# A change to a kernel

A Trainium2 kernel in Tile for eight cores. Each change is traced through the code before it is run; then its result is given, and at the end why.

## The inputs

From the reference program:

~~~python
kernel_name = 'mk_adaln_d1_jaxref_r4_b07c2d'
_drawn_inputs = setup_float32
def setup_float32(seed: int=0):
    np.random.seed(seed)
    _w = jnp.asarray
    def _L0_attn_setup():
        import jax, jax.numpy as jnp
        import numpy as np
        B, P, D = (8, 256, 256)
        H, N = (16, 64)
        key = jax.random.key(0)
        k1, k2, k3 = jax.random.split(key, 3)
        inputs = jax.random.normal(k1, (B, P, D), dtype=jnp.float32)
        w_qkv = jax.random.normal(k2, (H, 3, D, N), dtype=jnp.float32) * 0.05
        w_o = jax.random.normal(k3, (N * H, D), dtype=jnp.float32) * 0.05
        return {'inputs': inputs, 'w_qkv': w_qkv, 'w_o': w_o}
    _L0_attn_in = _L0_attn_setup()
    def _L0_ffn_setup():
        import jax, jax.numpy as jnp
        import numpy as np
        B, S, HID, DFF, E, K = (4, 512, 256, 1024, 8, 512)
        key = jax.random.key(0)
        ks = jax.random.split(key, 4)
        sc_h = 1.0 / np.sqrt(HID)
        sc_f = 1.0 / np.sqrt(DFF)
        return {'x': jax.random.normal(ks[0], (B, S, HID), jnp.float32), 'router_w': jax.random.normal(ks[1], (HID, E), jnp.float32) * sc_h, 'router_b': jnp.zeros((E,), jnp.float32), 'w1': jax.random.normal(ks[2], (E, HID, DFF), jnp.float32) * sc_h, 'b1': jnp.zeros((E, DFF), jnp.float32), 'w2': jax.random.normal(ks[3], (E, DFF, HID), jnp.float32) * sc_f, 'b2': jnp.zeros((E, HID), jnp.float32)}
    _L0_ffn_in = _L0_ffn_setup()
    _L0_c = _w((lambda *s: np.random.randn(*s).astype(np.float32) * 0.05)(8, 256))
    _L0_wmod = _w((lambda *s: np.random.randn(*s).astype(np.float32) * 0.05)(256, 6 * 256) * 256 ** (-0.5))
    _d = {'L0_attn_inputs': _L0_attn_in['inputs'], 'L0_attn_w_qkv': _L0_attn_in['w_qkv'], 'L0_attn_w_o': _L0_attn_in['w_o'], 'L0_ffn_router_w': _L0_ffn_in['router_w'], 'L0_ffn_router_b': _L0_ffn_in['router_b'], 'L0_ffn_w1': _L0_ffn_in['w1'], 'L0_ffn_b1': _L0_ffn_in['b1'], 'L0_ffn_w2': _L0_ffn_in['w2'], 'L0_ffn_b2': _L0_ffn_in['b2'], 'L0_c': _L0_c, 'L0_wmod': _L0_wmod}
    _x0 = _d['L0_attn_inputs']
    _d['L0_attn_inputs'] = jax.random.normal(jax.random.fold_in(jax.random.key(0), 1), (8, 1024, 256), dtype=_x0.dtype)
    del _x0
    return _d
def setup_float32(seed=0):
    import zlib
    import numpy as np
    out = dict(_drawn_inputs(seed))
    spreads = {'L0_ffn_router_b': (0.0, 2.0), 'L0_ffn_b1': (0.0, 2.0), 'L0_ffn_b2': (0.0, 2.0)}
    factors = {'L0_attn_w_qkv': 3.036, 'L0_attn_w_o': 3.014}
    for name, (base, spread) in spreads.items():
        noise = np.random.default_rng([zlib.crc32(name.encode()), seed]).standard_normal(out[name].shape)
        drawn = base * np.exp(spread * noise) if base else spread * noise
        out[name] = jnp.asarray(drawn.astype(out[name].dtype))
    for name, factor in factors.items():
        out[name] = (out[name] * factor).astype(out[name].dtype)
    return out
def setup_inputs():
    return {k: jnp.asarray(v).astype(jnp.bfloat16) for k, v in setup_float32(0).items()}
~~~

## The kernel

This version passes the check below. Parts that the changes do not touch are left out, as marked.

~~~python
import numpy as np
import concourse.bass as bass
import concourse.tile as tile
from concourse import mybir
# ... lines 5 to 10 stand in the diff
GROUPS = [list(range(8))]
MESH = ("core_a", "core_b", "hbm")
D = 256
T = 1024
NT = T // 128
H = 16
N = 64
E = 8
# ... lines 19 to 29 left out
def kernel(tc, ins, outs):
# ... lines 31 to 39 left out
    b2_d = ins["L0_ffn_b2"]
# ... lines 41 to 44 left out
    with ExitStack() as st:
        cpool = st.enter_context(tc.tile_pool(name="const", bufs=1))
        wpool = st.enter_context(tc.tile_pool(name="w", bufs=1))
        work = st.enter_context(tc.tile_pool(name="work", bufs=2))
        ph1 = ExitStack()
        kvp = st.enter_context(tc.tile_pool(name="kv", bufs=1))
        apool = ph1.enter_context(tc.tile_pool(name="attn", bufs=1))
        ptp = ph1.enter_context(tc.tile_pool(name="pt", bufs=8))
        pap = ph1.enter_context(tc.tile_pool(name="pa", bufs=5))
        qtp = ph1.enter_context(tc.tile_pool(name="qt", bufs=4))
        awk = ph1.enter_context(tc.tile_pool(name="awk", bufs=2))
        ps_s = ph1.enter_context(tc.tile_pool(name="ps_s", bufs=3, space=bass.MemoryType.PSUM))
        ps_a = ph1.enter_context(tc.tile_pool(name="ps_a", bufs=1, space=bass.MemoryType.PSUM))
# ... lines 58 to 76 left out
        def load_wq(h0, h1):
            nc.sync.dma_start(out=wq_sb[:, h0:h1].rearrange("p h a n -> p (h a) n"), in_=wqv[:, 3 * h0:3 * h1, :])
# ... lines 79 to 88 left out
        nc.sync.dma_start(out=rb_sb[:], in_=rb_d.rearrange("(o e) -> o e", o=1).broadcast_to([128, E]))
        b1_sb = wpool.tile([128, E, 8], BF16, name="b1_sb")
        b1f = wpool.tile([128, E, 8], F32, name="b1f")
        b2_sb = wpool.tile([128, D], BF16, name="b2_sb")
        nc.sync.dma_start(out=b1_sb[:], in_=b1_d.rearrange("e (p q) -> p e q", q=8))
# ... lines 94 to 96 left out
        w2_sb = wpool.tile([128, E, 8, D], BF16, name="w2_sb")
        for e in range(E):
            nc.sync.dma_start(out=w2_sb[:, e], in_=w2_d[e].rearrange("(p q) d -> p q d", q=8))
        iota_i = cpool.tile([128, 128], I32, name="iota_i")
        iota_p = cpool.tile([128, 1], I32, name="iota_p")
        iota_pf = cpool.tile([128, 1], F32, name="iota_pf")
        iota_b = cpool.tile([128, 128], BF16, name="iota_b")
        ident = cpool.tile([128, 128], BF16, name="ident")
# ... lines 105 to 112 left out
        def silu_c1():
            nc.gpsimd.tensor_copy(c32[:], c_sb[:])
            nc.scalar.activation(sg[:], c32[:], AF.Exp, scale=-1.0)
            nc.gpsimd.tensor_scalar(out=sg[:], in0=sg[:], scalar1=1.0, scalar2=None, op0=ALU.add)
        def silu_c2():
            nc.vector.reciprocal(sg[:], sg[:])
            nc.gpsimd.tensor_tensor(out=sc[:], in0=sg[:], in1=c32[:], op=ALU.mult)
# ... lines 120 to 125 left out
        def mod_columns(b0):
            mps = ps_s.tile([128, 4, 3], F32, name="mps", tag="sps")
# ... lines 128 to 135 left out
        def mod_gate(b, g):
            gps = ps_s.tile([128, D], F32, name="gps", tag="sps")
# ... lines 138 to 144 left out
            nc.vector.tensor_scalar(out=sgn, in0=gps[:], scalar1=0.0, scalar2=2.0, op0=ALU.is_ge, op1=ALU.mult)
            nc.vector.scalar_tensor_tensor(out=g[:], in0=sgn, scalar=-1.0, in1=gps[:], op0=ALU.add, op1=ALU.mult)
# ... lines 147 to 149 left out
        gb = cpool.tile([128, D], F32, name="gb")
# ... lines 151 to 159 left out
        va = kvp.tile([128, NT, H * N], BF16, name="va")
# ... lines 161 to 192 left out
        def proj_half(pr, a, qh, dst, eng=None, ring=False):
# ... lines 194 to 203 left out
            else:
                nc.scalar.copy(dst, pp[:])
        def f_k(pr, qh):
            proj_half(pr, 1, qh, KT[:, pr, qh * 512:(qh + 1) * 512])
        def f_q(pr, qh, eng=None):
            q = qtp.tile([128, 512], BF16, name="qt")
            proj_half(pr, 0, qh, q[:], eng, eng is not None)
            QT[(pr, qh)] = q
        def f_v(g, tp, eng=None):
            vps = (ps_a.tile([128, 2, 4, 64], F32, name="vps", tag="fl") if g else
                   ps_s.tile([128, 2, 4, 64], F32, name="vps", tag="sps"))
# ... lines 215 to 221 left out
            dst = va[:, 2 * tp:2 * tp + 2, 256 * g:256 * g + 256]
            if eng is None:
                with tc.high_priority():
                    nc.vector.tensor_copy(dst, vps[:].rearrange("p t h n -> p t (h n)"))
            else:
                nc.scalar.copy(dst, vps[:].rearrange("p t h n -> p t (h n)"))
# ... lines 228 to 232 left out
        def row_sums(u, half):
            if half == 0:
                accs[u].append(ps_a.tile([128, 512], F32, name="lsum", tag="fl"))
# ... lines 236 to 240 left out
        def scores(cell):
# ... lines 242 to 244 left out
            for kt in (2 * c, 2 * c + 1):
                sps = ps_s.tile([128, 2, 512], F32, name="sps", tag="sps")
                for hd in range(2):
                    p0 = hd * 64
                    nc.tensor.matmul(sps[:, hd, :], lhsT=KT[p0:p0 + 64, pr, kt * 128:(kt + 1) * 128],
                                     rhs=q[p0:p0 + 64, :], start=True, stop=True)
                pt = ptp.tile([128, 2, 512], BF16, name="pt")
                nc.scalar.activation(pt[:], sps[:], AF.Exp, scale=0.125)
                pts[(u, kt)] = pt
        def pair_sum(cell):
            u, c = cell
            if u < 15 or c < 2:
                pa = pap.tile([128, 2, 512], BF16, name="pa")
                eng = nc.vector if c % 2 else nc.gpsimd
                eng.tensor_tensor(out=pa[:], in0=pts[(u, 2 * c)][:], in1=pts[(u, 2 * c + 1)][:], op=ALU.add)
                pas[(u, c)] = pa
        def av(cell):
# ... lines 262 to 271 left out
            if u == 15 and c >= 2:
                if c == 2:
                    accs[u].append(ps_a.tile([128, 512], F32, name="lsum", tag="fl"))
# ... lines 275 to 284 left out
            for kt in (k0, k1):
                for i in range(4):
                    nc.tensor.matmul(acc[32 * i:32 * i + 32, :],
                                     lhsT=va[:, kt, pr * 128 + 32 * i:pr * 128 + 32 * i + 32],
# ... lines 289 to 301 left out
        def finish_sums(u):
            lts[u] = awk.tile([128, 512], F32, name="lt", bufs=1)
            nc.vector.transpose(lts[u][:], accs[u][1][:])
        rls = {}
        def finish_rec(u):
            ltc = lts[u][:].rearrange("p (b c) -> p b c", c=32)
            for h2 in range(2):
                for r in range(2):
                    d = 64 * h2 + 32 * r
                    nc.vector.tensor_tensor(out=lall[d:d + 32, u, :], in0=ltc[64 * h2:64 * h2 + 32, :, 0],
                                            in1=ltc[64 * h2 + 32:64 * h2 + 64, :, 0], op=ALU.add)
            rls[u] = awk.tile([128, 16], F32, name="rl")
            nc.vector.reciprocal(rls[u][:], lall[:, u, :])
        def finish_unit(u):
            pr, qh = units[u]
            acc = accs.pop(u)[0]
            rl = rls.pop(u)
            last = u == 15
            if not last:
                o_sb = osb.pop(u)
            rb = awk.tile([128, 512], F32, name="rb")
            if last:
                for k in range(2):
                    nc.vector.transpose(rb[:, 256 * k:256 * k + 256].rearrange("p (b c) -> p b c", c=32),
                                        rl[:, 8 * k:8 * k + 8].unsqueeze(2).broadcast_to([128, 8, 32]))
                    nc.vector.tensor_tensor(out=cT[:, pr, qh * 512 + 256 * k:qh * 512 + 256 * k + 256],
                                            in0=acc[:, 256 * k:256 * k + 256], in1=rb[:, 256 * k:256 * k + 256],
                                            op=ALU.mult)
                return
            nc.vector.transpose(rb[:].rearrange("p (b c) -> p b c", c=32),
                                rl[:].unsqueeze(2).broadcast_to([128, 16, 32]))
            nc.gpsimd.tensor_tensor(out=cT[:, pr, qh * 512:(qh + 1) * 512], in0=o_sb[:], in1=rb[:], op=ALU.mult)
        n2 = cpool.tile([128, NT, D], BF16, name="n2")
        sco = cpool.tile([128, E, NT], F32, name="sco")
        rbf = cpool.tile([128, E], F32, name="rbf")
        mv2 = cpool.tile([128, NT, 2], F32, name="mv2")
        rs2 = cpool.tile([128, NT], F32, name="rs2")
        def f_wog(prs):
            for pr in prs:
# ... lines 341 to 352 stand in the diff
            nc.gpsimd.tensor_copy(spw[:], sp[:].unsqueeze(3).broadcast_to([128, 2, 3, 128]))
            nc.vector.tensor_scalar(out=triu[:], in0=iota_b[:], scalar1=iota_pf[:], scalar2=None, op0=ALU.is_gt)
            for k, (shift, nb) in enumerate(SHIFTS):
                nc.vector.tensor_scalar(out=jsall[:, k, :], in0=iota_i[:, 0:16], scalar1=shift, scalar2=None,
                                        op0=ALU.logical_shift_left)
        wp2 = cpool.tile([128, 2, 2, E], BF16, name="wp2")
        sw2 = cpool.tile([128, 2, 2, E], BF16, name="sw2")
# ... lines 360 to 364 left out
        def f_wp():
            t1 = work.tile([128, 2, E], F32, name="wpf")
            nc.vector.tensor_tensor(out=t1[:], in0=rw_sb[:], in1=modc[:, 4, :].unsqueeze(2).broadcast_to([128, 2, E]),
                                    op=ALU.mult)
            split(wp2, t1)
            t2 = work.tile([128, 2, E], F32, name="wpf2")
            nc.vector.tensor_tensor(out=t2[:], in0=rw_sb[:], in1=modc[:, 3, :].unsqueeze(2).broadcast_to([128, 2, E]),
                                    op=ALU.mult)
            split(sw2, t2)
        def f_cst():
            cps = ps_s.tile([128, 2, 2, E], F32, name="cstp", tag="sps")
            for k, src in enumerate((wp2, sw2)):
                for j in range(2):
                    nc.tensor.matmul(cps[:, k].rearrange("p a e -> p (a e)"), lhsT=ones[:],
                                     rhs=src[:, j].rearrange("p a e -> p (a e)"), start=(j == 0), stop=(j == 1))
            ct = work.tile([128, 2, 2, E], F32, name="cstt")
            nc.vector.tensor_copy(ct[:], cps[:])
            nc.vector.tensor_tensor(out=cst[:], in0=ct[:, :, 0], in1=ct[:, :, 1], op=ALU.add)
            nc.vector.tensor_tensor(out=cst[:, 1], in0=cst[:, 1], in1=rbf[:], op=ALU.add)
# ... lines 384 to 386 left out
        def f_xt(j):
            tp = ps_s.tile([128, T], BF16, name="xtp", tag="sps")
            for t in range(NT):
                nc.tensor.transpose(tp[:, t * 128:(t + 1) * 128], x_sb[:, t, j:D:2], ident[:])
            xT[j] = half_n2(j)
            nc.vector.tensor_copy(xT[j], tp[:])
        def f_xw():
            xp = ps_s.tile([128, NT, 2, E], F32, name="xwp", tag="sps")
# ... lines 395 to 399 left out
            nc.vector.tensor_tensor(out=xw[:], in0=xw[:], in1=xp[:, :, 1], op=ALU.add)
# ... lines 401 to 403 left out
        def f_wot(j):
            tp = ps_s.tile([128, 8, 128], BF16, name="wtp", tag="sps")
            for pr in range(8):
                nc.tensor.transpose(tp[:, pr, :], wo_sb[:, pr, j:D:2], ident[:])
            woT[j] = half_n2(j).rearrange("p (c k) -> p c k", c=8)
            nc.vector.tensor_copy(woT[j], tp[:])
        def f_wow():
            wp = ps_s.tile([128, 8, 2, E], F32, name="wowp", tag="sps")
# ... lines 412 to 415 left out
            ws = awk.tile([128, 8, E], F32, name="ws", bufs=1)
            nc.vector.tensor_copy(ws[:], wp[:, :, 0])
            nc.vector.tensor_tensor(out=ws[:], in0=ws[:], in1=wp[:, :, 1], op=ALU.add)
            nc.vector.tensor_copy(wo_sb[:, :, D:D + E], ws[:])
            nc.vector.tensor_tensor(out=wo_sb[:, :, D + E:], in0=ws[:], in1=wo_sb[:, :, D:D + E], op=ALU.subtract)
        def x_mm(yps, t):
            for i in range(4):
                nc.tensor.matmul(yps[32 * i:32 * i + 32], lhsT=ident[:, 32 * i:32 * i + 32], rhs=x_sb[:, t, :],
# ... lines 424 to 430 left out
        def out_fin(yps, t):
            nc.vector.tensor_tensor(out=x2[:, t, :], in0=yps[:, 0:D], in1=x_sb[:, t, 0:D], op=ALU.add)
            ln_stats(x2[:, t, :], mv2[:, t, :])
            nc.vector.tensor_tensor(out=xr[:, t, :], in0=yps[:, D:D + E], in1=xw[:, t, :], op=ALU.add)
            nc.vector.tensor_tensor(out=xr[:, t, :], in0=xr[:, t, :], in1=yps[:, D + E:], op=ALU.add)
        def f_out(t):
            yps = ps_s.tile([128, D + 2 * E], F32, name="yps", tag="sps")
            out_mm(yps[:], t, range(8))
            out_fin(yps[:], t)
        def f_router(mid=None):
            ln_rstd(mv2[:], rs2[:])
            lg = work.tile([128, NT, E], F32, name="lg", bufs=1)
            nc.vector.tensor_tensor(out=lg[:], in0=mv2[:, :, 0:1].broadcast_to([128, NT, E]),
                                    in1=cst[:, 0].unsqueeze(1).broadcast_to([128, NT, E]), op=ALU.mult)
            nc.vector.tensor_tensor(out=lg[:], in0=xr[:], in1=lg[:], op=ALU.subtract)
            nc.vector.tensor_tensor(out=lg[:], in0=lg[:], in1=rs2[:].unsqueeze(2).broadcast_to([128, NT, E]),
                                    op=ALU.mult)
            nc.vector.tensor_tensor(out=lg[:], in0=lg[:], in1=cst[:, 1].unsqueeze(1).broadcast_to([128, NT, E]),
                                    op=ALU.add)
            if mid:
                mid()
            mx = work.tile([128, NT], F32, name="mx", bufs=1)
            nc.vector.reduce_max(mx[:], lg[:], axis=AX.X)
            nc.vector.tensor_tensor(out=lg[:], in0=lg[:], in1=mx[:].unsqueeze(2).broadcast_to([128, NT, E]),
                                    op=ALU.subtract)
            nc.scalar.activation(lg[:], lg[:], AF.Exp)
            sm = work.tile([128, NT], F32, name="sm", bufs=1)
            nc.vector.reduce_sum(sm[:], lg[:], axis=AX.X)
            nc.vector.reciprocal(sm[:], sm[:])
            nc.vector.tensor_tensor(out=sco[:].rearrange("p e t -> p t e"), in0=lg[:],
                                    in1=sm[:].unsqueeze(2).broadcast_to([128, NT, E]), op=ALU.mult)
        def f_n2(t0, n):
            for t in range(t0, t0 + n):
                nc.gpsimd.tensor_scalar(out=n2[:, t, :], in0=x2[:, t, :], scalar1=mv2[:, t, 0:1],
                                        scalar2=rs2[:, t:t + 1], op0=ALU.subtract, op1=ALU.mult)
        okb = cpool.tile([128, 17], BF16, name="okb")
        def row_sums_ok():
            src = lall[:, 0:15].rearrange("p u q -> p (u q)")
            ok1 = work.tile([128, 240], F32, name="ok1", bufs=1)
            nc.vector.tensor_scalar(out=ok1[:], in0=src, scalar1=L_MIN, scalar2=None, op0=ALU.is_ge)
            nc.vector.scalar_tensor_tensor(out=ok1[:], in0=src, scalar=L_MAX, in1=ok1[:],
                                           op0=ALU.is_le, op1=ALU.mult)
            with nc.allow_low_precision("counts up to 240 are exact"):
                nc.vector.reduce_sum(okb[:, 16:17], ok1[:], axis=AX.X)
        def row_sums_ok_last():
            ok2 = work.tile([128, 2, 16], F32, name="ok2", bufs=1)
            nc.gpsimd.tensor_scalar(out=ok2[:, 0], in0=lall[:, 15], scalar1=L_MIN, scalar2=None, op0=ALU.is_ge)
            nc.gpsimd.tensor_scalar(out=ok2[:, 1], in0=lall[:, 15], scalar1=L_MAX, scalar2=None, op0=ALU.is_le)
            nc.gpsimd.tensor_tensor(out=okb[:, 0:16], in0=ok2[:, 0], in1=ok2[:, 1], op=ALU.mult)
        def count_ok():
            op = ps_a.tile([128, 17], F32, name="acc")
            nc.tensor.matmul(op[:], lhsT=ones[:], rhs=okb[:], start=True, stop=True)
            tot = work.tile([128, 1], F32, name="oktot", bufs=1)
            ok3 = work.tile([128, 17], F32, name="ok3", bufs=1)
            nc.scalar.activation(ok3[:], op[:], AF.Identity, accum_out=tot[:])
            return tot
        def attention_bad(tot):
            bad = work.tile([128, 1], I32, name="bad", bufs=1)
            nc.vector.tensor_scalar(out=bad[:], in0=tot[:], scalar1=128 * 256 - 0.5, scalar2=None, op0=ALU.is_lt)
            return bad
        def attention_true_max():
            with tc.For_i(0, 8) as i:
                kst = awk.tile([128, T], BF16, name="o_sb")
                vst = awk.tile([128, NT, 128], BF16, name="o_sb")
                wst = awk.tile([128, 2, 128], BF16, name="wst", bufs=1)
                qst = half_n2(0)
                cst_ = half_n2(1)
                nc.vector.tensor_copy(kst[:], KT[:, bass.ds(i, 1), :].rearrange("p o t -> p (o t)"))
                nc.vector.tensor_copy(vst[:], va[:, :, bass.ds(i * 128, 128)])
                nc.vector.tensor_copy(wst[:], wq_sb[:, bass.ds(i * 2, 2), 0, :])
# ... lines 501 to 508 left out
                with tc.For_i(0, NT) as qt:
                    qq = awk.tile([128, 128], BF16, name="qq", bufs=1)
                    nc.vector.tensor_copy(qq[:], qst[:, bass.ds(qt * 128, 128)])
                    oc = ps_a.tile([128, 128], F32, name="acc")
                    for hd in range(2):
                        p0 = 64 * hd
                        sp_ = ps_s.tile([128, T], F32, name="sps", tag="sps")
# ... lines 516 to 518 left out
                        nm = work.tile([128, 1], F32, name="nm")
                        nc.vector.reduce_max(nm[:], sp_[:], axis=AX.X)
                        nc.vector.tensor_scalar(out=nm[:], in0=nm[:], scalar1=-0.125, scalar2=None, op0=ALU.mult)
                        pt = ptp.tile([128, T], BF16, name="pt")
                        l_ = work.tile([128, 1], F32, name="l_")
                        nc.scalar.activation(pt[:], sp_[:], AF.Exp, bias=nm[:], scale=0.125, accum_out=l_[:])
                        nc.vector.reciprocal(l_[:], l_[:])
                        nc.vector.tensor_scalar(out=pt[:], in0=pt[:], scalar1=l_[:], scalar2=None, op0=ALU.mult)
                        tp = ps_s.tile([128, T], BF16, name="tp", tag="sps")
                        for kt in range(NT):
                            nc.tensor.transpose(tp[:, kt * 128:(kt + 1) * 128], pt[:, kt * 128:(kt + 1) * 128], ident[:])
                        pT = ptp.tile([128, T], BF16, name="pt")
                        nc.scalar.copy(pT[:], tp[:])
# ... lines 532 to 535 left out
                    nc.vector.tensor_copy(cst_[:, bass.ds(qt * 128, 128)], oc[:])
                nc.vector.tensor_copy(cT[:, bass.ds(i, 1), :].rearrange("p o t -> p (o t)"), cst_)
            with tc.For_i(0, NT) as t:
                ct = awk.tile([128, 8, 128], BF16, name="o_sb")
                nc.vector.tensor_copy(ct[:], cT[:, :, bass.ds(t * 128, 128)])
                yps = ps_s.tile([128, D + 2 * E], F32, name="yps", tag="sps")
# ... lines 542 to 544 left out
                nc.vector.tensor_copy(xt, x_sb[:, bass.ds(t, 1), 0:D].rearrange("p o d -> p (o d)"))
                nc.vector.tensor_tensor(out=xt, in0=xt, in1=yps[:, 0:D], op=ALU.add)
                nc.vector.tensor_copy(x2[:, bass.ds(t, 1), :].rearrange("p o d -> p (o d)"), xt)
                mvt = work.tile([128, 2], F32, name="mvt")
                ln_stats(xt, mvt[:])
                nc.vector.tensor_copy(mv2[:, bass.ds(t, 1), :].rearrange("p o d -> p (o d)"), mvt[:])
                xrt = work.tile([128, E], F32, name="xrt")
                nc.vector.tensor_copy(xrt[:], xw[:, bass.ds(t, 1), :].rearrange("p o d -> p (o d)"))
                nc.vector.tensor_tensor(out=xrt[:], in0=xrt[:], in1=yps[:, D:D + E], op=ALU.add)
                nc.vector.tensor_tensor(out=xrt[:], in0=xrt[:], in1=yps[:, D + E:], op=ALU.add)
                nc.vector.tensor_copy(xr[:, bass.ds(t, 1), :].rearrange("p o d -> p (o d)"), xrt[:])
            f_router()
        ALLENG = {mybir.EngineType.PE, mybir.EngineType.DVE, mybir.EngineType.Activation, mybir.EngineType.Pool}
        fill = {i: [] for i in range(64)}
# ... lines 559 to 562 left out
        fill[0] += [later_half]
        fill[1] += [lambda: f_k(0, 1), lambda: f_v(0, 2), lambda: f_v(0, 3)]
        fill[10] += [lambda: f_js()]
        due = []
        for u, (pr, qh) in enumerate(units):
            if u:
                due.append((4 * u - 2, need("q", pr, qh)))
# ... lines 570 to 573 left out
        due.sort(key=lambda d: d[0])
        slot = 1
        for d, (f, a) in due:
            slot = max(slot + 1, d - 8)
            assert slot <= d, (slot, d, f, a)
            fill[slot].append(lambda f=f, a=a: f(*a))
        fill[16] += [lambda: mod_gate(2, ga)]
        fill[20] += [lambda: mod_columns(3)]
# ... lines 582 to 589 stand in the diff
        fill[41] += [lambda: f_wow()]
        fill[43] += [lambda: f_xt(0)]
        fill[45] += [lambda: f_xt(1)]
        fill[47] += [lambda: f_xw()]
        for t in range(4):
            fill[52 + 2 * t] += [lambda t=t: f_out(t)]
        def prewarm(n):
            wt = ps_s.tile([128, 128], F32, name="wt", tag="sps")
            for k in range(n):
                nc.tensor.matmul(wt[:], lhsT=ones[:], rhs=ones[:], start=True, stop=True)
        with tc.manual_schedule(engines=ALLENG):
# ... lines 601 to 603 left out
            nc.gpsimd.tensor_copy(iota_b[:], iota_i[:])
            nc.gpsimd.tensor_copy(iota_pf[:], iota_p[:])
            prewarm(44)
            nc.vector.memset(b2_sb[:], 0.0)
            nc.vector.tensor_scalar(out=ident[:], in0=iota_b[:], scalar1=iota_pf[:], scalar2=None, op0=ALU.is_equal)
# ... lines 609 to 619 left out
            prewarm(4)
            ln1_ev(0, tps)
            f_q(0, 0, nc.scalar)
            ln1_stats((6, 7))
            ln1_rstd(1)
            f_k(0, 0)
            f_v(0, 0, nc.scalar)
            f_v(0, 1, nc.scalar)
# ... lines 628 to 634 stand in the diff
                    f()
                if i + 1 < 64:
                    scores(cells[i + 1])
                pair_sum(cells[i])
                if cells[i][1] == 2 and i > 4:
                    finish_unit(cells[i][0] - 1)
                av(cells[i])
                if cells[i][1] == 0 and i:
# ... lines 643 to 645 left out
                if i == 62:
                    yp = {}
                    for t in (4, 5):
                        yp[t] = ps_s.tile([128, D + 2 * E], F32, name="yps", tag="sps")
                        x_mm(yp[t][:], t)
                        out_mm(yp[t][:], t, range(6), True)
                if i == 63:
                    for t in (4, 5):
                        out_mm(yp[t][:], t, (6,), True)
            yp[6] = ps_s.tile([128, D + 2 * E], F32, name="yps", tag="sps")
            yp[7] = ps_a.tile([128, D + 2 * E], F32, name="yps7", tag="fl")
            for t in (6, 7):
                x_mm(yp[t][:], t)
                out_mm(yp[t][:], t, range(7), True)
        with tc.manual_schedule(engines=ALLENG):
            row_sums_ok_last()
            for t in range(4, 8):
                out_mm(yp[t][:], t, (7,), True)
                stt = work.tile([128, 6], F32, name="bnst", bufs=4)
                nc.vector.bn_stats(stt[:], yp[t][:, 0:D])
                nc.vector.reduce_sum(xr[:, t, :], yp[t][:, D:D + 2 * E].rearrange("p (a e) -> p e a", a=2), axis=AX.X)
                nc.vector.bn_aggr(mv2[:, t, :], stt[:])
                nc.scalar.copy(x2[:, t, :], yp[t][:, 0:D])
            tot = count_ok()
            bad = []
            f_router(lambda: bad.append(attention_bad(tot)))
            (bad,) = bad
        badv = nc.values_load(bad[0:1, 0:1], min_val=0, max_val=1)
        with tc.If(badv > 0, preferred_fallthrough_block=False):
            attention_true_max()
        ph1.close()
        ovf = st.enter_context(tc.tile_pool(name="ovf", bufs=1))
        ps_m = st.enter_context(tc.tile_pool(name="ps_m", bufs=7, space=bass.MemoryType.PSUM))
        bpool = st.enter_context(tc.tile_pool(name="moe", bufs=1))
# ... lines 680 to 696 stand in the diff
                th = work.tile([128, nb], F32, name=f"thr{nb}")
                nc.vector.tensor_tensor(out=th[:].bitcast(I32), in0=js,
                                        in1=prefix[:].bitcast(I32).broadcast_to([128, nb]), op=ALU.bitwise_or)
                thr = th[:]
            fill()
            mk = work.tile([128, 16, 64], BF16, name="mk", bufs=1)
            nc.vector.tensor_tensor(out=mk[:, 0:nb], in0=rall.unsqueeze(1).broadcast_to([128, nb, 64]),
                                    in1=thr.unsqueeze(2).broadcast_to([128, nb, 64]), op=ALU.is_ge)
            fill()
            return mk, thr, nb
        def search_cnt(mk, thr, nb):
            cps = ps_m.tile([128, nb, 4], F32, name="cps", tag="cps", bufs=1)
            for k in range(16):
                nc.tensor.matmul(cps[:], lhsT=ones[:], rhs=mk[:, 0:nb, 4 * k:4 * k + 4], start=(k == 0), stop=(k == 15))
            return cps, thr, nb
        def search_b(cps, thr, nb, fill=nothing):
            cnt = work.tile([128, nb], F32, name=f"cnt{nb}")
            nc.vector.reduce_sum(cnt[:], cps[:], axis=AX.X)
            fill()
            sel = work.tile([128, nb], F32, name=f"sel{nb}")
            nc.vector.scalar_tensor_tensor(out=sel[:], in0=cnt[:], scalar=KSEL - 0.5, in1=thr,
                                           op0=ALU.is_ge, op1=ALU.mult)
            fill()
            p2 = work.tile([128, 1], F32, name="prefix", bufs=3)
            nc.vector.reduce_max(p2[:], sel[:], axis=AX.X)
            fill()
            return p2
        def warm(n):
            wt = ps_m.tile([128, 512], F32, name="wt", tag="m")
            for k in range(n):
                nc.tensor.matmul(wt[:], lhsT=ident[:], rhs=w1_sb[:, 0, 0, 0:512], start=True, stop=True)
        def share(prefix, name):
            thrs = cpool.tile([128, 8, 1], F32, name="thrs" + name)
            myt = cpool.tile([128, 1], F32, name="myt" + name)
            nc.vector.tensor_copy(myt[:], prefix[:])
# ... lines 732 to 737 stand in the diff
            prefix = search_b(*pend)
        thrc = share(prefix, "c")
        rounds = SHIFTS[3:]
        mkp = search_mk(prefix, *rounds.pop(0))
        mask = cpool.tile([128, E, NT], BF16, name="mask")
        nc.vector.tensor_tensor(out=mask[:], in0=sco[:], in1=thrc, op=ALU.is_ge)
        pps = ps_m.tile([128, E, NT], F32, name="pps", tag="m")
        nc.tensor.matmul(pps[:], lhsT=triu[:], rhs=mask[:], start=True, stop=False, skip_group_check=True)
        for s in range(1, NT):
            nc.tensor.matmul(pps[:, :, s:], lhsT=ones[:], rhs=mask[:, :, :NT - s], start=False, stop=(s == NT - 1),
                             skip_group_check=True)
        pend = search_cnt(*mkp)
        pos = cpool.tile([128, E, NT], F32, name="pos")
        nc.vector.tensor_scalar(out=pos[:], in0=mask[:], scalar1=-4096.0, scalar2=4096.0, op0=ALU.mult, op1=ALU.add)
        nc.vector.tensor_tensor(out=pos[:], in0=pos[:], in1=pps[:], op=ALU.add)
        warm(4)
        S = bpool.tile([128, NT, E, 128], BF16, name="S")
        ST = bpool.tile([128, E, T], BF16, name="ST")
        gT = bpool.tile([128, 2, E, 128], BF16, name="gT")
        h1 = bpool.tile([128, E, 8, 128], BF16, name="h1")
        eo = bpool.tile([128, E, D], BF16, name="eo")
        gm = cpool.tile([128, NT, E, 2], BF16, name="gm")
# ... lines 760 to 762 left out
        fin = [bpool.tile([128, n, D], BF16, name=f"fin{c}") for c, (t0, n) in enumerate(CH)]
        recv = [(KT, va)[t0 // 4][:, :, (t0 % 4) * D:(t0 % 4 + n) * D].rearrange("p r (t d) -> p r t d", t=n)
                for t0, n in CH]
        posx = {}
        def expand(t):
            posx[t] = KT[:, t, :].rearrange("p (e m) -> p e m", e=E)
            src = pos[:, :, t:t + 1].broadcast_to([128, E, 128])
            if t % 2 == 0:
                nc.scalar.copy(posx[t], src)
            else:
                nc.gpsimd.tensor_copy(posx[t], src)
        def gather(t):
            nc.vector.tensor_tensor(out=S[:, t], in0=iota_b[:].unsqueeze(1).broadcast_to([128, E, 128]), in1=posx[t],
                                    op=ALU.is_equal)
            for j in range(2):
                for eh in range(2):
                    nc.tensor.matmul(gp[eh][j][:], lhsT=n2[:, t, j::2], rhs=S[:, t, 4 * eh:4 * eh + 4, :],
                                     start=(t == 0), stop=(t == NT - 1))
        def gather_ev(eh):
            nc.scalar.activation(gT[:, 0, 4 * eh:4 * eh + 4, :], gp[eh][0][:], AF.Identity,
# ... lines 783 to 827 stand in the diff
        nc.gpsimd.tensor_scalar(out=iota128[:], in0=iota_b[:, 1:NT + 1], scalar1=float(CAP), scalar2=None, op0=ALU.mult)
        ni = work.tile([128, 1], I32, name="ni", bufs=1)
        def extra_rounds():
            cp = ps_m.tile([128, E, NT], F32, name="cp", tag="m")
            nc.tensor.matmul(cp[:], lhsT=ones[:], rhs=mask[:], start=True, stop=True)
            yield
            ce = work.tile([128, E], F32, name="ce", bufs=1)
            nc.vector.reduce_sum(ce[:], cp[:], axis=AX.X)
            yield
            cm = work.tile([128, 1], F32, name="cm", bufs=1)
            nc.vector.reduce_max(cm[:], ce[:], axis=AX.X)
            yield
            nr = work.tile([128, NT], F32, name="nr", bufs=1)
            nc.vector.tensor_scalar(out=nr[:], in0=iota128[:], scalar1=cm[:], scalar2=None, op0=ALU.is_lt)
            yield
            ns = work.tile([128, 1], F32, name="ns", bufs=1)
# ... lines 844 to 846 left out
        def overflow(nrv):
            posr = ovf.tile([128, E, NT], F32, name="posr")
            nc.vector.tensor_copy(posr[:], pos[:])
            with tc.For_i(0, nrv):
                nc.vector.tensor_scalar(out=posr[:], in0=posr[:], scalar1=-float(CAP), scalar2=None, op0=ALU.add)
                with tc.For_i(0, E) as e:
                    def flat(ap):
                        return ap.rearrange("p o t -> p (o t)")
                    pe = ovf.tile([128, NT], F32, name="pe")
                    nc.vector.tensor_copy(pe[:], flat(posr[:, bass.ds(e, 1), :]))
                    gme = ovf.tile([128, NT, 2], BF16, name="gme")
# ... lines 858 to 865 stand in the diff
                    nc.vector.tensor_copy(w2e[:], w2_sb[:, bass.ds(e, 1)].rearrange("p o q d -> p (o q) d"))
                    S2 = ovf.tile([128, NT, 128], BF16, name="S2")
                    for t in range(NT):
                        nc.vector.tensor_scalar(out=S2[:, t, :], in0=iota_b[:], scalar1=pe[:, t:t + 1], scalar2=None,
                                                op0=ALU.is_equal)
                    g2 = ovf.tile([128, 2, 128], BF16, name="g2")
                    for j in range(2):
                        gp2 = ps_m.tile([128, 128], F32, name="gp2", tag="m")
# ... lines 874 to 876 left out
                        nc.vector.tensor_scalar(out=g2[:, j, :], in0=gp2[:], scalar1=modc[:, 4, j:j + 1],
                                                scalar2=modc[:, 3, j:j + 1], op0=ALU.mult, op1=ALU.add)
                    gsp2 = ps_m.tile([128, 2], F32, name="gsp2", tag="m")
                    for t in range(NT):
                        nc.tensor.matmul(gsp2[:], lhsT=S2[:, t, :], rhs=gme[:, t, :], start=(t == 0), stop=(t == NT - 1))
                    gs2 = ovf.tile([128, 1], F32, name="gs2")
                    nc.vector.reduce_sum(gs2[:], gsp2[:], axis=AX.X)
                    h2 = ovf.tile([128, 8, 128], BF16, name="h2")
                    for q in range(8):
                        hp2 = ps_m.tile([128, 128], F32, name="hp2", tag="m")
                        for j in range(2):
                            nc.tensor.matmul(hp2[:], lhsT=w1e[:, j, q::8], rhs=g2[:, j, :], start=(j == 0), stop=(j == 1))
# ... lines 889 to 896 stand in the diff
                    st2 = ps_m.tile([128, T], BF16, name="st2", tag="m")
                    for t in range(NT):
                        nc.tensor.transpose(st2[:, t * 128:(t + 1) * 128], S2[:, t, :], ident[:])
                    ST2 = ovf.tile([128, T], BF16, name="ST2")
                    nc.scalar.copy(ST2[:], st2[:])
                    for k in range(4):
                        yo2 = ps_m.tile([128, 2, D], F32, name="yo2", tag="m")
# ... lines 904 to 906 left out
                        nc.vector.tensor_tensor(out=x2[:, 2 * k:2 * k + 2, :], in0=yo2[:], in1=x2[:, 2 * k:2 * k + 2, :],
                                                op=ALU.add)
        gp = [[ps_m.tile([128, 4, 128], F32, name=f"gp{j}", tag="m") for j in range(2)] for eh in range(2)]
# ... lines 910 to 913 left out
        def emit_one():
            if todo:
                gather(todo.pop(0))
            next(extra, None)
        emit_one()
        emit_one()
        p = search_b(*pend, emit_one)
        mkp = search_mk(p, *rounds.pop(0), emit_one)
        while todo:
            emit_one()
        for _ in extra:
            pass
# ... lines 926 to 947 stand in the diff
        from concourse.replica_groups import get_dma_mask_from_physical, logical_to_physical_core_id
        from concourse.libnrt import PhysicalAddress
        ov = out.rearrange("r (p t) d -> p r t d", p=128)
# ... lines 951 to 960 stand in the diff
                    base = arm.logical - me
                    phys = [logical_to_physical_core_id(base + r, arm.node_id_4) for r in range(8)]
                    root = PhysicalAddress.from_phys(phys[0])
                    if me:
                        cc.remote_dma(recv[c][:, me], fin[c][:], remote_sem=cc.sems[c], pid=root.pnc,
                                      routing_id=root.rid,
                                      dma_engine_mask=get_dma_mask_from_physical(phys[me], phys[0]))
# ... lines 968 to 974 left out
~~~

## The check

Each version is built for the chip and then run in the instruction-level simulator with its race detector on. The run must end, and the outputs must be finite and agree with the reference within bounds. A version can fail by a data race, a semaphore race, a deadlock, NaN or inf, wrong values, a read of memory that it has not written, or a refusal by the build. The simulator fills memory that was never written with NaN and refuses most reads of bytes that still belong to an earlier tile. Tile gives a tile its slot at its first write; tiles of one tag take their slots in the order in which the code first writes them, while other ready work may be reordered; a deadlock over slots is found when the kernel is built.

## Change 1, to the kernel above

~~~diff
--- before.py
+++ after.py
@@ -5,6 +5,7 @@
 F32 = mybir.dt.float32
 BF16 = mybir.dt.bfloat16
 I32 = mybir.dt.int32
+I16 = mybir.dt.int16
 AF = mybir.ActivationFunctionType
 ALU = mybir.AluOpType
 AX = mybir.AxisListType
@@ -341,12 +342,6 @@
                 nc.vector.tensor_tensor(out=wo_sb[:, pr, 0:D], in0=wo_sb[:, pr, 0:D], in1=ga[:], op=ALU.mult)
         SHIFTS = [(26, 16), (22, 16), (19, 8), (16, 8), (13, 8), (10, 8), (7, 8), (4, 8), (0, 16)]
         jsall = cpool.tile([128, len(SHIFTS), 16], I32, name="jsall")
-        b1T = cpool.tile([128, 128], BF16, name="b1T")
-        def f_b1t():
-            nc.gpsimd.memset(b1T[:], 0.0)
-            bp = ps_s.tile([64, 128], BF16, name="bp", tag="sps")
-            nc.tensor.transpose(bp[:], b1_sb[:].rearrange("p e q -> p (e q)"), ident[:])
-            nc.vector.tensor_copy(b1T[0:64, :], bp[:])
         def f_js():
             nc.gpsimd.tensor_copy(b1f[:], b1_sb[:])
             nc.gpsimd.tensor_copy(rbf[:], rb_sb[:])
@@ -582,8 +577,8 @@
         for k in range(4):
             fill[21 + 2 * k] += [lambda k=k: f_wog((2 * k, 2 * k + 1))]
         fill[26] += [lambda: mod_gate(5, gb)]
+        fill[27] += [lambda: nc.vector.tensor_tensor(out=b2_sb[:], in0=b2_sb[:], in1=gb[:], op=ALU.mult)]
         fill[28] += [lambda: f_wp()]
-        fill[31] += [lambda: f_b1t()]
         fill[33] += [lambda: f_cst()]
         fill[36] += [lambda: f_wot(0)]
         fill[38] += [lambda: f_wot(1)]
@@ -628,7 +623,7 @@
             ln1_norm(1)
             prewarm(4)
             scores(cells[0])
-        nc.sync.dma_start(out=b2_sb[0:E, :], in_=b2_d[:, :])
+        nc.sync.dma_start(out=b2_sb[0:2 * E, :], in_=b2_d[:, :].unsqueeze(1).broadcast_to([E, 2, D]))
         with tc.manual_schedule(engines={mybir.EngineType.PE, mybir.EngineType.DVE}):
             for i in range(64):
                 for f in fill[i]:
@@ -680,17 +675,29 @@
         moe_sched = tc.manual_schedule(engines=ALLENG)
         moe_sched.__enter__()
         rcv = cpool.tile([128, 8, NT], F32, name="rcv")
+        gtok = bpool.tile([128, T], BF16, name="gtok")
         from concourse.kernels.custom_comms import mesh
         mesh.tile_mesh_alltoall_device(tc, rcv[:], sco[:], replica_groups=GROUPS)
         f_n2(0, 8)
-        selb = bpool.tile([128, E, 128], BF16, name="selb")
-        nc.gpsimd.tensor_scalar(out=selb[:], in0=iota_b[:, 0:E].unsqueeze(2).broadcast_to([128, E, 128]),
-                                scalar1=iota_pf[:], scalar2=None, op0=ALU.is_equal)
         rall = rcv[:].rearrange("p r t -> p (r t)")
+        rhx = va[:, 1, :].rearrange("p (r n) -> p r n", n=16)
+        nc.scalar.copy(rhx, rall.bitcast(BF16)[:, 1::2].unsqueeze(2).broadcast_to([128, 64, 16]))
+        nc.gpsimd.memset(gtok[:], 0.0)
         def nothing():
             pass
         def search_mk(prefix, shift, nb, fill=nothing):
             js = jsall[:, SHIFTS.index((shift, nb)), 0:nb]
+            if prefix is not None and shift >= 16:
+                th = work.tile([128, nb], I16, name=f"thh{nb}")
+                nc.vector.tensor_tensor(out=th[:], in0=js.bitcast(I16)[:, 1::2],
+                                        in1=prefix[:].bitcast(I16)[:, 1:2].broadcast_to([128, nb]), op=ALU.bitwise_or)
+                thr = th[:].bitcast(BF16)
+                fill()
+                mk = va[:, 0, :].rearrange("p (r n) -> p r n", n=16)
+                nc.vector.tensor_tensor(out=mk[:, :, 0:nb], in0=rhx[:, :, 0:nb],
+                                        in1=thr.unsqueeze(1).broadcast_to([128, 64, nb]), op=ALU.is_ge)
+                fill()
+                return mk.rearrange("p r n -> p n r"), thr, nb
             if prefix is None:
                 thr = js.bitcast(F32)
             else:
@@ -732,6 +739,7 @@
             mesh.tile_mesh_allgather_device(tc, thrs[:], myt[:], "R p f -> S p R f", replica_groups=GROUPS)
             return thrs[:].rearrange("p e o -> p (e o)").unsqueeze(2).broadcast_to([128, E, NT])
         prefix = None
+        warm(6)
         for k, r in enumerate(SHIFTS[:3]):
             pend = search_cnt(*search_mk(prefix, *r))
             warm(6)
@@ -783,45 +791,59 @@
                                  bias=modc[:, 3, 0:1], scale=modc[:, 4, 0:1])
             nc.vector.tensor_scalar(out=gT[:, 1, 4 * eh:4 * eh + 4, :], in0=gp[eh][1][:], scalar1=modc[:, 4, 1:2],
                                     scalar2=modc[:, 3, 1:2], op0=ALU.mult, op1=ALU.add)
-        def scatter_matrix(e):
+        def scatter_matrix(e, dve=False):
             sp_t = ps_m.tile([128, T], BF16, name="sp_t", tag="m")
             for t in range(NT):
                 nc.tensor.transpose(sp_t[:, t * 128:(t + 1) * 128], S[:, t, e, :], ident[:])
-            nc.scalar.copy(ST[:, e, :], sp_t[:])
+            if dve:
+                nc.vector.tensor_copy(ST[:, e, :], sp_t[:])
+            else:
+                nc.scalar.copy(ST[:, e, :], sp_t[:])
         def ffn1(e):
+            evs = []
             for qg in range(2):
                 hp = ps_m.tile([128, 4, 128], F32, name="hp", tag="m")
-                if qg == 0:
-                    nc.tensor.matmul(hp[:], lhsT=b1T[:], rhs=ident[:, 8 * e:8 * e + 4].unsqueeze(2).broadcast_to([128, 4, 128]),
-                                     start=True, stop=False, skip_group_check=True)
                 for q4 in range(4):
                     q = qg * 4 + q4
                     for j in range(2):
                         nc.tensor.matmul(hp[:, q4, :], lhsT=w1_sb[:, e, j, q::8], rhs=gT[:, j, e, :],
-                                         start=(qg == 1 and j == 0), stop=(j == 1), skip_group_check=True)
-                if qg == 0:
-                    nc.vector.tensor_scalar_max(h1[:, e, 0:4, :], hp[:], 0.0)
-                else:
-                    for q4 in range(4):
-                        nc.scalar.activation(h1[:, e, 4 + q4, :], hp[:, q4, :], AF.Relu, bias=b1f[:, e, 4 + q4:5 + q4])
-        def gates(thre):
+                                         start=(j == 0), stop=(j == 1))
+                for q4 in range(4):
+                    q = qg * 4 + q4
+                    if qg == 0:
+                        evs.append(lambda hp=hp, q=q: nc.vector.tensor_scalar(
+                            out=h1[:, e, q, :], in0=hp[:, q, :], scalar1=b1f[:, e, q:q + 1], scalar2=0.0, op0=ALU.add,
+                            op1=ALU.max))
+                    else:
+                        nc.scalar.activation(h1[:, e, q, :], hp[:, q4, :], AF.Relu, bias=b1f[:, e, q:q + 1])
+            return evs
+        def gates_a(thre):
             mg = work.tile([128, E, NT], F32, name="mg", bufs=1)
             nc.vector.tensor_tensor(out=mg[:], in0=sco[:], in1=thre, op=ALU.is_ge)
             nc.vector.tensor_tensor(out=mg[:], in0=mg[:], in1=sco[:], op=ALU.mult)
             mgv = mg[:].rearrange("p e t -> p t e")
             nc.vector.tensor_copy(gm[:, :, :, 0], mgv)
             nc.vector.tensor_tensor(out=gm[:, :, :, 1], in0=mgv, in1=gm[:, :, :, 0], op=ALU.subtract)
+        def gates_b():
             gp = ps_m.tile([128, E, 2], F32, name="gsp", tag="m")
             for e in range(E):
                 for t in range(NT):
                     nc.tensor.matmul(gp[:, e, :], lhsT=S[:, t, e, :], rhs=gm[:, t, e, :], start=(t == 0),
                                      stop=(t == NT - 1))
             nc.vector.reduce_sum(gs[:], gp[:], axis=AX.X)
+            gt = ps_m.tile([128, T], BF16, name="gt", tag="m")
+            for t in range(NT):
+                nc.tensor.transpose(gt[0:2 * E, t * 128:(t + 1) * 128], gm[:, t].rearrange("p e k -> p (e k)"), ident[:])
+            nc.scalar.copy(gtok[0:2 * E, :], gt[0:2 * E, :])
+        def combine(yp, t, es):
+            for e in es:
+                nc.tensor.matmul(yp[:], lhsT=ST[:, e, t * 128:(t + 1) * 128], rhs=eo[:, e, :], start=(e == 0), stop=False)
+            if E - 1 in es:
+                nc.tensor.matmul(yp[:], lhsT=gtok[:, t * 128:(t + 1) * 128], rhs=b2_sb[:], start=False, stop=True)
         def ffn2(e):
             ep = ps_m.tile([128, D], F32, name="ep", tag="m")
             for q in range(8):
-                nc.tensor.matmul(ep[:], lhsT=h1[:, e, q, :], rhs=w2_sb[:, e, q, :], start=(q == 0), stop=False)
-            nc.tensor.matmul(ep[:], lhsT=selb[:, e, :], rhs=b2_sb[:], start=False, stop=True)
+                nc.tensor.matmul(ep[:], lhsT=h1[:, e, q, :], rhs=w2_sb[:, e, q, :], start=(q == 0), stop=(q == 7))
             nc.vector.scalar_tensor_tensor(out=eo[:, e, :], in0=ep[:], scalar=gs[:, e:e + 1], in1=gb[:],
                                            op0=ALU.mult, op1=ALU.mult)
         iota128 = work.tile([128, NT], F32, name="iota128", bufs=1)
@@ -858,8 +880,6 @@
                     nc.vector.tensor_copy(gme[:], gm[:, :, bass.ds(e, 1), :].rearrange("p t o k -> p t (o k)"))
                     b1e = ovf.tile([128, 8], F32, name="b1e")
                     nc.vector.tensor_copy(b1e[:], flat(b1f[:, bass.ds(e, 1), :]))
-                    se = ovf.tile([128, 128], BF16, name="se")
-                    nc.vector.tensor_copy(se[:], flat(selb[:, bass.ds(e, 1), :]))
                     w1e = ovf.tile([128, 2, DFF], BF16, name="w1e")
                     nc.vector.tensor_copy(w1e[:], w1_sb[:, bass.ds(e, 1)].rearrange("p o j f -> p (o j) f"))
                     w2e = ovf.tile([128, 8, D], BF16, name="w2e")
@@ -889,8 +909,7 @@
                         nc.scalar.activation(h2[:, q, :], hp2[:], AF.Relu, bias=b1e[:, q:q + 1])
                     ep2 = ps_m.tile([128, D], F32, name="ep2", tag="m")
                     for q in range(8):
-                        nc.tensor.matmul(ep2[:], lhsT=h2[:, q, :], rhs=w2e[:, q, :], start=(q == 0), stop=False)
-                    nc.tensor.matmul(ep2[:], lhsT=se[:], rhs=b2_sb[:], start=False, stop=True)
+                        nc.tensor.matmul(ep2[:], lhsT=h2[:, q, :], rhs=w2e[:, q, :], start=(q == 0), stop=(q == 7))
                     eo2 = ovf.tile([128, D], BF16, name="eo2")
                     nc.vector.scalar_tensor_tensor(out=eo2[:], in0=ep2[:], scalar=gs2[:], in1=gb[:],
                                                    op0=ALU.mult, op1=ALU.mult)
@@ -926,22 +945,35 @@
         gather_ev(0)
         gather_ev(1)
         for e in range(E):
-            ffn1(e)
+            evs = ffn1(e)
+            def evict():
+                if evs:
+                    evs.pop(0)()
             if mkp:
                 pend = search_cnt(*mkp)
-            scatter_matrix(e)
+            else:
+                while evs:
+                    evict()
+            scatter_matrix(e, e in (5, 7))
             if mkp:
-                p = search_b(*pend)
+                evict()
+                p = search_b(*pend, evict)
                 mkp = None
                 if rounds:
-                    mkp = search_mk(p, *rounds.pop(0))
+                    mkp = search_mk(p, *rounds.pop(0), evict)
                 else:
                     thre = share(p, "e")
+                while evs:
+                    evict()
             if e == 1:
                 nrv = nc.values_load(ni[0:1, 0:1], min_val=0, max_val=7)
-        gates(thre)
+            if e == 6:
+                gates_a(thre)
+        gates_b()
         for e in range(E):
             ffn2(e)
+        yp0 = ps_m.tile([128, D], F32, name="yp0", tag="cps", bufs=1)
+        combine(yp0, 0, range(E - 1))
         with tc.If(nrv > 0, preferred_fallthrough_block=False):
             overflow(nrv)
         moe_sched.__exit__(None, None, None)
@@ -951,10 +983,12 @@
         with tc.collective(replica_groups=GROUPS, shared_outs=recv, sems=NCH) as cc:
             for c, (t0, TC) in enumerate(CH):
                 for t in range(t0, t0 + TC):
-                    yp = ps_m.tile([128, D], F32, name="yp", tag="m")
-                    for e in range(E):
-                        nc.tensor.matmul(yp[:], lhsT=ST[:, e, t * 128:(t + 1) * 128], rhs=eo[:, e, :],
-                                         start=(e == 0), stop=(e == E - 1))
+                    if t:
+                        yp = ps_m.tile([128, D], F32, name="yp", tag="m")
+                        combine(yp, t, range(E))
+                    else:
+                        yp = yp0
+                        combine(yp, t, (E - 1,))
                     nc.vector.tensor_tensor(out=fin[c][:, t - t0, :], in0=yp[:], in1=x2[:, t, :], op=ALU.add)
                 for arm in tc.SwitchCoreId([mybir.EngineType.Pool, mybir.EngineType.SP], n=256):
                     me = arm.logical % 8
~~~

### Trace

1. The diff in order:
 - I16 is added.
 - `b1T`/`f_b1t` and its fill[31] go.
 - fill[27] multiplies `b2_sb` by `gb` on VectorE.
 - The b2 DMA now writes 16 rows, each expert twice.
 - `gtok` [128,1024] BF16 replaces `selb` [128,8,128] in bpool.
 - `rhx` and a 16-bit `mk` live in `va[:,1]` and `va[:,0]`.
 - A `warm(6)` is added.
 - `scatter_matrix` gets a VectorE form.
 - `ffn1` loses its bias matmul and returns deferred evictions.
 - `gates` splits into a and b, with transposes into `gt`.
 - `combine` adds `gtok`·`b2_sb`.
 - `ffn2` and `overflow` lose their b2 matmul.
 - The e loop interleaves evictions.
 - `yp0` takes the PSUM tag cps.
 - The output loop uses `yp0` at t = 0.

2. b2 rows. The source `b2_d[:, :].unsqueeze(1).broadcast_to([E, 2, D])` has 8·2·256 = 4096 elements, and `b2_sb[0:2 * E, :]` has 16·256 = 4096. In order, partition 2e+k gets b2[e]. The two sides have different rank (3 against 2), and the printed lines do not show whether the builder compares shapes. A repeated source is legal for a DMA. Rows 16 to 127 keep `nc.vector.memset(b2_sb[:], 0.0)`, so none is NaN. The DMA has a write-after-write dependency on the memset, which Tile tracks.

3. fill[27]. Is `gb` there? `mod_gate(5, gb)` is in fill[26], emitted one trip earlier, and the multiply reads both operands on VectorE. All 128 rows of `gb` are used by the old `eo` formula, so they are written. Rows 16 up become 0·gb = 0. BF16 out with an F32 second input is an ordinary tensor_tensor. The later readers of `b2_sb` are only `combine`, so the pre-multiplied value meets no old consumer: ffn2's and overflow's b2 matmuls are both removed.

4. 16-bit search. The first round has prefix None, takes the old path and returns work tile `mk` [128,16,64]. Rounds 22, 19 and 16 take the new path; 13 and below take the old one. `rall.bitcast(BF16)` is [128,128], and `[:, 1::2]` gives the 64 high halves. A score is nonnegative and the threshold's low 16 bits are zero for shift ≥ 16, so score ≥ thr exactly when its truncated high half ≥ thr. `js.bitcast(I16)[:, 1::2]` gives nb halves; the largest, 15<<22, fits. `prefix[:].bitcast(I16)[:, 1:2]` is the high half, and its low half is zero after round 26. A bitwise or on 16-bit lanes is exact in VectorE's raw-bit mode, as the Trainium skill's page on scalar operands and raw-bit mode states for uint16 streams.

5. Who writes `mk` and `rhx` before they are read? `rhx` is [128,64,16], copied by ScalarE after the alltoall fills `rcv`; BF16 to BF16 through fp32 is exact. `mk[:, :, 0:nb]` is written and `search_cnt` reads only `mk[:, 0:nb, 4 * k:4 * k + 4]` of the rearranged "p n r" view. The remaining columns hold old attention values and are not read. 1024 elements of va[:,0] = 64·16 agrees.

6. Does `va` clash with `recv`? The chunks with t0//4 = 1 receive into `va` from other cores. The last search use of va is the shift-16 round's count, before the gather ends; `KT` is used the same way by `posx`, even later. `tc.collective(..., shared_outs=recv)` names the buffers, so the local accessors stand ahead of it; attention's reads of va precede the new writes by ordinary dependency. No unordered pair appears.

7. Rounds by hand. `rounds` has six. Shift 16 is popped before the gather, 13 after `search_b(*pend, emit_one)`. e=0 counts 13 and makes 10; e=1 makes 7; e=2 makes 4; e=3 makes 0; e=4 counts 0 and, with rounds empty, sets `thre`. `gates_a(thre)` at e=6 is therefore bound. `search_b` multiplies a BF16 `thr` into an F32 `sel`, exactly.

8. Evictions. ffn1 returns 4 lambdas with hp and q bound by default. With mkp set: one `evict()`, three fills in `search_b`, total 4; search_mk then finds the list empty. At e=5..7 they drain before `scatter_matrix`. Every h1[:, e, 0:4] is written before ffn2. Slots: two hp and one sp_t per trip out of 7; VectorE frees hp before the next trip's work needs it back, and no eviction waits on a later tile. `hp[:, q, :]` with q 0..3 is in range.

9. ffn1 accumulation. Each q4 group in a bank opens at j=0 and closes at j=1 before the next opens. The Trainium skill's PSUM page says first_mm clears bits, not data, so completed columns survive. The bias: `b1f[:, e, q:q+1]` matches lhsT columns `q::8`, since b1 is split "(p q)". Add then max with 0 is relu(x + b1). b1f is written by `f_js` in fill[10].

10. gates_b. `gm[:, t]` as (e k) is [128,16]; the transpose writes `gt[0:16, ...]` in 128-column runs, even and aligned. ScalarE reads exactly those partitions into `gtok[0:16]`; rows 16 up are zero from the GpSimd memset on SBUF. Row 2e+k meets b2 row 2e+k, and hi+lo gives the gate. Overflow tokens carry their gate in gm, so their bias arrives through gtok too: counted once.

11. yp0. Tag cps has one buffer; its last user is the count of shift 0 at e=4, read by reduce_sum. The slot is free by then. `combine(yp0, 0, range(7))` opens at e=0; the close comes after the If with e=7 then gtok. overflow uses only tag m, in other banks, and changes x2, read later by the fin add. No other first_mm touches that bank.

12. Space and the rest: gtok and selb are both 2 KiB; b1T frees 256 bytes. `warm` is defined before its new call, and w1_sb and ident are long since written. PSUM stays 7 + 1 banks.

13. Weighing. No race, unwritten read or cycle was found, and the arithmetic agrees. The riskiest new access is the scratch in `va`, closed by the shared_outs naming and the early last use. What remains open is the builder's acceptance of the rank-differing b2 DMA, whose element counts match. A pass is the forecast.

Verdict before the run: it passes the check (chance of passing: 77 in 100).

### Result

The version passed the check.

## Why change 1 passed

A near version deadlocked:

~~~text
concourse.bass_interp.DeadlockException: Deadlock detected!
Tile gp2_4278 (needed by I-4230, BassTileConditionalBlock from kernel.py::977) is waiting for a slot of tag 'm' of pool 'ps_m' (bufs=7); only 1 of that tag's slots is held (by yp_4222), but this control-flow block can't start until as many are free as its body uses.
If the tiles on a line above must be live at the same time, raise bufs= for their tag or give some of them another tag.
Core 0, ins I-4385, InstTensorTensor from kernel.py::992 deadlocked waiting for instruction I-4367, InstTensorTensor from kernel.py::926 to complete in instruction I-4385
[cut]
~~~

From that version to this one:

~~~diff
--- before.py
+++ after.py
@@ -973,5 +973,5 @@
         for e in range(E):
             ffn2(e)
-        yp0 = ps_m.tile([128, D], F32, name="yp", tag="m")
+        yp0 = ps_m.tile([128, D], F32, name="yp0", tag="cps", bufs=1)
         combine(yp0, 0, range(E - 1))
         with tc.If(nrv > 0, preferred_fallthrough_block=False):
~~~

The change opens an accumulation before a conditional block and closes it after. `combine(yp0, 0, range(E - 1))` writes before `with tc.If(nrv > 0, ...)`; the last matmuls and the only read of `yp0`, the `fin` addition, come after the block. The tile therefore keeps its PSUM slot across it.

The near version's message states the rule: the block "can't start until as many are free as its body uses". There `yp0` was named `yp` with tag `m`, and `yp_4222` held one slot of 7. Six free slots were not enough, so the body is charged with all seven; its printed tiles `gp2`, `gsp2`, `hp2`, `ep2`, `st2`, `yo2` carry that tag. The block waited for `yp_4222`, whose release lies beyond the block. The message's last line gives the other half of the cycle: the `fin` addition, which reads `yp0` and `x2`, waits for the addition into `x2` at the end of `overflow`, inside the block.

`yp0 = ps_m.tile([128, D], F32, name="yp0", tag="cps", bufs=1)` removes the cycle. No printed tile of `overflow` uses `cps`. Its one slot was last used by the count of the shift-0 round, which `search_b` reads at e=4, before `yp0` is first written. The kernel before the change made its `yp` tiles only after the block. Simulator only; chip not run.

The trace in hindsight. The forecast was right. Step 11 decided it: it found `cps` free and `overflow` on tag `m`. It argued only from banks and accumulation, never from the block's need for every `m` slot while `yp0` is live, so the near fault was avoided without being seen.

Step 5 is false in "The remaining columns hold old attention values": the first 16-bit round is (22, 16), which fills all 16 columns, so later 8-column rounds leave that round's mask there.

The result settles step 2's open doubt about the differing ranks. Step 6's ordering of peers' writes behind local readers was a guess about the collective, and the chunk list is left out.

To carry over. When a PSUM accumulation is opened before a `tc.If` and finished after it, count the slots of its tag that the body uses: if the body takes all of them, give the live tile another tag.
